# A change to a kernel

A Trainium2 kernel in Tile for eight cores. Each change is traced through the code before it is run; then its result is given, and at the end why.

## The inputs

From the reference program:

~~~python
kernel_name = 'mk_seq_postln_d1_jaxref_r4_c0add1'
~~~

The reference program's inputs, by name, type and shape, before any split over the cores:

~~~text
L0_attn_x: bfloat16 [4, 2048, 256]
L0_attn_A: bfloat16 [16, 16]
L0_attn_B: bfloat16 [16, 256]
L0_attn_C: bfloat16 [256, 16]
L0_attn_D: bfloat16 [256, 256]
L0_attn_gamma: bfloat16 [256]
L0_attn_beta: bfloat16 [256]
L0_ffn_w_gate: bfloat16 [704, 256]
L0_ffn_w_up: bfloat16 [704, 256]
L0_ffn_w_down: bfloat16 [256, 704]
~~~

## The kernel

This version passes the check below.

~~~python
import ml_dtypes
import numpy as np
from concourse import mybir
from concourse.libnrt import PhysicalAddress, get_dma_mask_from_physical, logical_to_physical_core_id
BF, F32, FP16, I16, U32 = mybir.dt.bfloat16, mybir.dt.float32, mybir.dt.float16, mybir.dt.int16, mybir.dt.uint32
ALU, ACT, ET = mybir.AluOpType, mybir.ActivationFunctionType, mybir.EngineType
AX = mybir.AxisListType
MAGIC = 1.5 * 2.0**32
PIECES = [(0, 1), (2, 3), (4, 5), (6,), (7,)]
EPS = 1e-5
K14 = 2.0**14
ORDER = """
W:11 t2i t1i t1a t3i c1:1 tx:0 q1:1 cr c1:2 xT:0 tx:1 mask q1:2 puh c1:4 xT:1 tx:2 gf pul t2b pG c2:1 tx:3 Gp q2:1 xT:2 rh c2:2 e:0 xT:3 q2:2 gam e:1
pY0 tvh e:2 mn c2:4 e:3 t3b tvl pm w1a Y0 snd c3:1 pYo rhr w1b q3:1 w1c la c3:2 w2a w1p pb pYp w2b q3:2 bb w2c c3:4 lb Y1:1:1 pC q3:4 vb lc w2p Y1:3
w1e pS Y1:0:1 pD Cre tws w1f Y1:2 w1g c3:8 pZ Dp:1 w2e q3:8 w2f p3 Y2 w1t w2g P3 Dp:0 W:1 car w2t w1x Eb W:1 xm:0 Sm:0 w2x attn:0 xe:0 wsm xm:1 Sm:1
v1:0 bc xm:2 r1:0 xm:3 t3:0 amx:0 v2:0 W:1 attn:1 xe:2 r2:0 xe:1 v1:1 rk:0 xn:0 r1:1 xs1:0 xs2:0 t3:1 xs4:0 v2:1 W:8 attn:2 wcr xs5:0 wcs r2:1 cx:0:1
wc:3:1 wc:2 pt:0 xe:3 v1:2 xqT:0 amx:1 r1:2 xn:1 wc:1 gate:0 rk:1 t3:2 xs1:1 v2:2 attn:3 xs2:1 amx:2 silu:0 r2:2 wc:5 up:0 xs4:1 xn:2:1 v1:3 rk:2 xs5:1
wc:4 r1:3 xs1:2 cx:1:1 upe:0 xs2:2 pt:1 t3:3 mul:0 v2:3 attn:4 xs4:2 xqT:1 r2:3 amh:0 up:1 v1:4 xs5:2 hs1:0 xn:3 r1:4 amx:3 gate:1 upe:1 hs2:0 cx:2
t3:4 silu:1 hs3:0 rk:3 pt:2 attn:5 xs1:3 xqT:2 hs4:0 wc:0:1 xs2:3 ch:0 mul:1 gate:2 v2:4 xs4:3 v1:5 amh:1 up:2 silu:2 xs5:3 r1:5 ph:0 amx:4 upe:2 hs1:1
r2:4 t3:5 hT:0 hs2:1 cx:3 attn:6 mul:2 rk:4 v2:5 hs3:1 pt:3 down:0 r2:5 v1:6 xs1:4 hs4:1 xqT:3 amh:2 ch:1 xn:4 up:3 v3:0 xs2:4 rk:5:1 hs1:2 xn:5 xs4:4
gate:3 hs2:2 upe:3 r1:6 xs5:4 hs3:2 ph:1 r3:0 silu:3 t3:6 cx:4 hs4:2 fin:0 attn:7 amx:5 hT:1 mul:3 ch:2 pt:4 xs1:5 down:1 amh:3 v1:7 v2:6 xs2:5 xqT:4
amx:6 r2:6 ph:2 v3:1 hs1:3 xs4:5 up:4 xn:6:1 hT:2 r3:1 rk:6:1 xs5:5 hs2:3 gate:4 cx:5 xs1:6 fin:1 hs3:3 upe:4 send:0 xs2:6 pt:5 down:2 hs4:3 r1:7
xqT:5:1 silu:4 xs4:6 ch:3 t3:7 mul:4 gate:5 v2:7 xs5:6 v3:2 amh:4 up:5 silu:5 r3:2 cx:6:1 r2:7 hs1:4 upe:5 pt:6 hs2:4 ph:3 rk:7 xqT:6:1 fin:2 hs3:4
up:6 hT:3 amx:7 hs4:4 down:3 mul:5 xn:7 ch:4 upe:6 xs1:7 amh:5 gate:6 v3:3 xs2:7 hs1:5 r3:3 xs4:7 ph:4 silu:6 hs2:5 xs5:7 hs3:5 fin:3 cx:7 hT:4 hs4:5
send:1 mul:6 pt:7 down:4 ch:5 xqT:7 amh:6 up:7 v3:4 hs1:6 hs2:6 r3:4 ph:5 upe:7 hs3:6 gate:7 hT:5:1 fin:4 hs4:6 silu:7 down:5 ch:6:1 mul:7 ph:6 v3:5
amh:7 hT:6 r3:5 hs1:7 fin:5 hs2:7 send:2 W:7 down:6 hs3:7 hs4:7 ch:7:1 v3:6 r3:6 W:3 ph:7 fin:6 hT:7:1 send:3 W:3 down:7 v3:7 r3:7 fin:7 send:4
""".split()
def input_shard_spec():
    return {"L0_attn_x": (("core_a", "core_b"), "hbm", None)}
def _consts():
    mask = np.zeros((128, 8), dtype=np.float32)
    for p in range(128):
        mask[p, 7 - p // 16] = 1.0
    return np.concatenate([np.eye(128, dtype=np.float32), mask], axis=1).astype(ml_dtypes.bfloat16)
def kernel(tc, ins, outs):
    nc = tc.nc
    x, out = ins["L0_attn_x"], outs[0]
    A, B, C, D = (ins["L0_attn_" + k] for k in "ABCD")
    gamma, beta = ins["L0_attn_gamma"], ins["L0_attn_beta"]
    wg, wu, wd = ins["L0_ffn_w_gate"], ins["L0_ffn_w_up"], ins["L0_ffn_w_down"]
    outv = out[:, :, :].rearrange("b s h -> (b s) h").rearrange("(r c j) h -> c r j h", r=8, c=128, j=8)
    dcst = nc.inline_tensor(_consts(), name="cst")
    V, S, P, T, SP = nc.vector, nc.scalar, nc.gpsimd, nc.tensor, nc.sync
    rt2 = 16.0 * EPS**0.5
    tr = logical_to_physical_core_id
    NP = len(PIECES)
    PJ = {j: (q, p.index(j)) for q, p in enumerate(PIECES) for j in p}
    with (
        tc.sbuf_pool(name="sb", bufs=1) as sb,
        tc.sbuf_pool(name="wk", bufs=4) as wk,
        tc.psum_pool(name="ps", bufs=1) as ps,
    ):
        wtile = sb.tile([128, 512], BF, name="wtile")
        T1 = sb.tile([128, 10, 16], F32, name="T1")
        T2 = sb.tile([128, 10, 16], F32, name="T2")
        Ag = sb.tile([128, 9, 16], F32, name="Ag")
        Vg = sb.tile([128, 4, 16], F32, name="Vg")
        Lst = sb.tile([128, 2, 4, 32], BF, name="Lst")
        Vb = sb.tile([128, 3, 16], BF, name="Vb")
        Bn = sb.tile([128, 256], BF, name="Bn")
        PU = sb.tile([128, 9, 16], BF, name="PU")
        TV = sb.tile([128, 16, 16], BF, name="TV")
        TW = sb.tile([128, 11, 16], BF, name="TW")
        P3 = sb.tile([128, 128], BF, name="P3")
        TA = sb.tile([128, 128], BF, name="TA")
        Y0 = sb.tile([128, 256], BF, name="Y0")
        Y1 = sb.tile([128, 256], BF, name="Y1")
        Y2 = sb.tile([128, 256], BF, name="Y2")
        Mn = sb.tile([128, 2, 256], BF, name="Mn")
        rhs2 = sb.tile([128, 2, 512], BF, name="rhs2")
        Gp = sb.tile([128, 2, 240], BF, name="Gp")
        def zero(ap):
            V.memset(ap.bitcast(U32), 0)
        V.memset(wtile[:], 0.0)
        V.memset(Bn[:], 0.0)
        V.memset(T1[:], 0.0)
        V.memset(T2[:], 0.0)
        V.memset(Ag[:], 0.0)
        V.memset(Vg[:], 0.0)
        AU = sb.tile([16, 2, 16], BF, name="AU")
        Cn = sb.tile([128, 2, 16], BF, name="Cn")
        gb = sb.tile([128, 2, 2], BF, name="gb")
        Dn = sb.tile([128, 2, 256], BF, name="Dn")
        cst = sb.tile([128, 136], BF, name="cst")
        ident = cst[:, 0:128]
        xt = sb.tile([128, 8, 256], BF, name="xt")
        xv = x[0, :, :].rearrange("(c j) h -> c j h", j=8)
        with nc.allow_non_contiguous_dma("small"):
            SP.dma_start(out=AU[:, 0, :], in_=A[:, :])
            P.dma_start(out=AU[:, 1, :], in_=A[:, :].rearrange("n m -> m n"))
            P.dma_start(out=Bn[0:16, :], in_=B[:, :])
            P.dma_start(out=Cn[:], in_=C[:, :].rearrange("(k p) n -> p k n", p=128))
        S.dma_start(out=cst[:], in_=dcst[:, :])
        for j in (0, 2, 4, 6):
            SP.dma_start(out=xt[:, j : j + 2, :], in_=xv[:, j : j + 2, :])
        with nc.allow_non_contiguous_dma("small"):
            SP.dma_start(out=gb[:, :, 0:1], in_=gamma[:].rearrange("(k p o) -> p k o", p=128, o=1))
            SP.dma_start(out=gb[:, :, 1:2], in_=beta[:].rearrange("(k p o) -> p k o", p=128, o=1))
        pid = SP.partition_id()
        wgu_in = sb.tile([88, 512], BF, name="wgu_in")
        for g, w in ((0, wg), (1, wu)):
            src = w[:, :].rearrange("(q b f e) h -> q f b e h", q=2, b=22, f=4, e=4)
            SP.dma_start(out=wgu_in[:, g * 256 : g * 256 + 256], in_=src[pid // 4, pid % 4, :, :, :])
        wd_in = sb.tile([64, 352], BF, name="wd_in")
        srcd = wd[:, :].rearrange("(b r e) (q i) -> r q b e i", b=16, r=8, e=2, q=2)
        SP.dma_start(out=Dn[:], in_=D[:, :].rearrange("(k p) h -> p k h", p=128))
        for q in range(2):
            SP.dma_start(out=wd_in[32 * q : 32 * q + 32, :], in_=srcd[pid, q, :, :, :])
        wall = sb.tile([128, 8, 556], BF, name="wall")
        wsend = sb.tile([128, 556], BF, name="wsend")
        back = sb.tile([16, 128], BF, name="back")
        gath = [sb.tile([128, 8, len(p), 256], BF, name=f"g{q}") for q, p in enumerate(PIECES)]
        outt = [sb.tile([128, len(p), 256], BF, name=f"outt{q}") for q, p in enumerate(PIECES)]
        mhalf = sb.tile([128, 1], F32, name="mhalf")
        ebias = sb.tile([128, 1], F32, name="ebias")
        t3 = sb.tile([128, 8, 257], BF, name="t3")
        r2all = sb.tile([128, 8], F32, name="r2all")
        xn = sb.tile([128, 8, 256], BF, name="xn")
        k14 = sb.tile([128, 1], F32, name="k14")
        xT = sb.tile([128, 8, 2, 128], BF, name="xT")
        Gam = sb.tile([128, 2, 256], BF, name="Gam")
        gf = sb.tile([128, 2, 1], F32, name="gf")
        bb = sb.tile([128, 256], BF, name="bb")
        Cr = sb.tile([128, 2, 8, 16], BF, name="Cr")
        Dp = sb.tile([128, 2, 512], BF, name="Dp")
        Crep = sb.tile([128, 512], BF, name="Crep")
        mask = sb.tile([128, 8, 128], BF, name="mask")
        xc = sb.tile([128, 8, 256], F32, name="xc")
        dum = sb.tile([128, 1], F32, name="dum")
        wmean = sb.tile([128, 6], F32, name="wmean")
        wdc = sb.tile([128, 6, 256], BF, name="wdc")
        Eb = sb.tile([128, 128], BF, name="Eb")
        Sm = [sb.tile([128, 4, 128], BF, name=f"Sm{i}") for i in range(2)]
        qgu = sb.tile([88, 512], BF, name="qgu")
        qd = sb.tile([64, 352], BF, name="qd")
        minv = 0xBB80BB80
        V.memset(rhs2[:, :, 0:256].bitcast(U32), minv)
        V.memset(Mn[:].bitcast(U32), minv)
        V.memset(Gp[:, :, 128:240], 0.0)
        for t in (PU, TV, Lst, Vb, TW, P3, TA, Y0, Y1, Y2):
            V.memset(t[:], 0.0)
        V.memset(wsend[:, 480:544], 0.0)
        V.memset(mhalf[:], -0.5)
        V.memset(ebias[:], EPS**0.5 / 16.0)
        V.memset(t3[:, :, 256:257], rt2)
        V.memset(k14[:], K14 / 6.0)
        S.activation(dum[:], wtile[:, 0:1], ACT.Silu)
        with tc.collective(
            replica_groups=[list(range(8))],
            shared_outs=[wall[:], Y0[:], back[:]] + [g[:] for g in gath],
            sems=NP + 2,
        ) as cc, tc.manual_schedule(engines={ET.PE, ET.DVE, ET.Activation, ET.Pool}):
            sw, se = cc.sems[NP], cc.sems[NP + 1]
            F = {}
            st = [dict() for _ in range(8)]
            G = {}
            def reg(name):
                def deco(f):
                    F[name] = f
                    return f
                return deco
            def mmul(o, l, r, start, stop, **kw):
                T.matmul(o, lhsT=l, rhs=r, start=start, stop=stop, **kw)
            @reg("W")
            def _(n):
                pw = ps.tile([128, 256], F32, name="pwarm", tag="pt")
                for _ in range(n):
                    mmul(pw[:], wtile[:, 0:128], wtile[:, 0:256], True, True)
            @reg("tx")
            def _(i):
                px = G[f"pxt{i}"] = ps.tile([128, 2, 2, 128], BF, name=f"pxt{i}", tag=("pa", "ph", "gate", "up")[i])
                for j in (2 * i, 2 * i + 1):
                    for kt in range(2):
                        T.transpose(px[:, j - 2 * i, kt, :], xt[:, j, 128 * kt : 128 * kt + 128], ident)
            @reg("xT")
            def _(i):
                S.copy(xT[:, 2 * i : 2 * i + 2, :, :], G[f"pxt{i}"][:])
            tabs = {1: (T1, 8), 2: (T2, 8)}
            def chain(t):
                tab, n = tabs[t]
                @reg(f"c{t}")
                def _(a):
                    pp = G[f"pp{t}{a}"] = ps.tile([16, a + 1, 16], F32, name=f"pp{a}", tag="pd")
                    mmul(pp[:, 0, :], tab[:, n + 1 - a, :], tab[:, n - a, :], True, True)
                    mmul(pp[:, 1:, :], tab[:, n - a, :], tab[:, n + 1 - a : n + 1, :], True, True)
                @reg(f"q{t}")
                def _(a):
                    V.tensor_copy(tab[0:16, n - 2 * a : n - a + 1, :], G[f"pp{t}{a}"][0:16])
            for t in (1, 2):
                chain(t)
            def small(n, name="pps"):
                return ps.tile([16, n, 16], F32, name=name, tag="pd")
            @reg("c3")
            def _(a):
                i = {1: 0, 2: 1, 4: 2, 8: 3}[a]
                if a == 8:
                    pp = G["pp38"] = small(1)
                    mmul(pp[:, 0, :], Vg[:, 3, :], Ag[:, 8, :], True, True)
                    return
                pp = G[f"pp3{a}"] = small(a + 1)
                mmul(pp[:, 0, :], Ag[:, a, :], Vg[:, i, :], True, True)
                mmul(pp[:, 1:, :], Vg[:, i, :], Ag[:, 1 : a + 1, :], True, True)
            @reg("q3")
            def _(a):
                pp = G[f"pp3{a}"]
                if a == 1 or a == 2:
                    V.tensor_copy(Vg[0:16, a, :], pp[:, 0, :])
                    V.tensor_copy(Ag[0:16, a + 1 : 2 * a + 1, :], pp[:, 1:, :])
                elif a == 4:
                    S.copy(Vg[0:16, 3, :], pp[:, 0, :])
                    S.copy(Ag[0:16, 8, :], pp[:, 4, :])
                else:
                    V.tensor_copy(TA[0:16, 0:16], pp[:, 0, :])
            @reg("t3i")
            def _():
                V.tensor_copy(Ag[0:16, 0, :], ident[0:16, 0:16])
                V.tensor_copy(Vb[0:16, 0, :], ident[0:16, 0:16])
            @reg("la")
            def _():
                P.tensor_copy(Lst[0:16, 0, 0:3, 0:16], Ag[0:16, 0:3, :])
            @reg("lb")
            def _():
                P.tensor_copy(Lst[0:16, 0, 3, 0:16], Ag[0:16, 3, :])
                P.tensor_copy(Lst[0:16, 1, 0, 0:16], Ag[0:16, 4, :])
                P.tensor_copy(Vb[0:16, 1, :], Vg[0:16, 2, :])
            F["lc"] = lambda: V.tensor_copy(Lst[0:16, 1, 1:4, 0:16], G["pp34"][:, 1:4, :])
            F["vb"] = lambda: V.tensor_copy(Vb[0:16, 2, :], G["pp34"][:, 0, :])
            @reg("pS")
            def _():
                pS = G["pS"] = ps.tile([128, 4, 16], F32, name="pS", tag="pd")
                mmul(pS[:, 0:3, :], Lst[:, 0, :, :], Vb[:], True, True)
                mmul(pS[:, 3, :], Lst[:, 1, :, :], Vb[:, 2, :], True, True)
            F["tws"] = lambda: V.tensor_copy(TW[:, 0:4, :], G["pS"][:])
            F["t1i"] = lambda: V.tensor_copy(T1[0:16, 9, :], ident[0:16, 0:16])
            F["t1a"] = lambda: V.tensor_copy(T1[0:16, 7:9, :], AU[:])
            F["t2i"] = lambda: V.tensor_copy(T2[0:16, 9, :], ident[0:16, 0:16])
            F["puh"] = lambda: V.tensor_copy(PU[0:16, 4:9, :], T1[0:16, 5:10, :])
            F["pul"] = lambda: V.tensor_copy(PU[0:16, 0:4, :], G["pp14"][0:16, 1:5, :])
            F["t2b"] = lambda: V.tensor_copy(T2[0:16, 7:9, :], G["pp14"][0:16, 0:2, :])
            F["tvh"] = lambda: V.tensor_copy(TV[0:16, 4:9, :], T2[0:16, 5:10, :])
            F["tvl"] = lambda: V.tensor_copy(TV[0:16, 0:4, :], G["pp24"][0:16, 1:5, :])
            @reg("t3b")
            def _():
                V.tensor_copy(Vg[0:16, 0, :], G["pp24"][0:16, 1, :])
                V.tensor_copy(Ag[0:16, 1, :], G["pp24"][0:16, 0, :])
            @reg("p3")
            def _():
                G["p3"] = ps.tile([128, 128], F32, name="p3", tag="pd")
                mmul(G["p3"][:], TA[:], PU[:, 1:9, :], True, True)
            F["P3"] = lambda: S.copy(P3[0:16, :], G["p3"][0:16])
            @reg("rh")
            def _():
                idp = ident.rearrange("p (b e) -> p e b", e=16)
                for kt in range(2):
                    V.tensor_scalar(
                        rhs2[:, kt, 0:256].rearrange("p (e b) -> p e b", e=16)[:, :, 8 * kt : 8 * kt + 8], idp, 1.0, -1.0 / 256, ALU.mult, ALU.add
                    )
            @reg("mn")
            def _():
                for kt in range(2):
                    V.tensor_scalar(Mn[:, kt, 128 * kt : 128 * kt + 128], ident, 1.0, -1.0 / 256, ALU.mult, ALU.add)
            F["gf"] = lambda: P.tensor_copy(gf[:], gb[:, :, 0:1])
            F["mask"] = lambda: P.tensor_copy(mask[:], cst[:, 128:136].unsqueeze(2).broadcast_to([128, 8, 128]))
            @reg("cr")
            def _():
                for kt in range(2):
                    P.tensor_copy(Cr[:, kt, :, :], Cn[:, kt, :].unsqueeze(1).broadcast_to([128, 8, 16]))
            @reg("gam")
            def _():
                for kt in range(2):
                    V.tensor_scalar(Gam[:, kt, :], rhs2[:, kt, 0:256], gf[:, kt, :], None, ALU.mult)
            @reg("pG")
            def _():
                G["pG"] = ps.tile([128, 2, 128], F32, name="pG", tag="pa")
                for kt in range(2):
                    mmul(G["pG"][:, kt, :], Bn[:, 128 * kt : 128 * kt + 128], PU[:, 1:9, :], True, True)
            F["Gp"] = lambda: S.copy(Gp[:, :, 0:128], G["pG"][:])
            @reg("pm")
            def _():
                G["pm"] = ps.tile([128, 2, 256], F32, name="pm", tag="pa")
                for ot in range(2):
                    for kt in range(2):
                        mmul(G["pm"][:, ot, :], Mn[:, kt, 128 * ot : 128 * ot + 128], Gam[:, kt, :], kt == 0, kt == 1)
            F["rhr"] = lambda: S.copy(rhs2[:, :, 256:512], G["pm"][:])
            @reg("pb")
            def _():
                G["pb"] = ps.tile([128, 256], F32, name="pb", tag="pa")
                for kt in range(2):
                    mmul(G["pb"][:], gb[:, kt, 1:2].broadcast_to([128, 128]), rhs2[:, kt, 0:256], kt == 0, kt == 1)
            F["bb"] = lambda: S.copy(bb[:], G["pb"][:])
            @reg("pC")
            def _():
                G["pC"] = ps.tile([128, 512], F32, name="pC", tag="pa")
                for kt in range(2):
                    mmul(G["pC"][:], Cr[:, kt, :, :], rhs2[:, kt, :], kt == 0, kt == 1)
            F["Cre"] = lambda: S.copy(Crep[:], G["pC"][:])
            @reg("pD")
            def _():
                G["pD"] = ps.tile([128, 2, 512], F32, name="pD", tag="up")
                for ht in range(2):
                    for kt in range(2):
                        mmul(G["pD"][:, ht, :], Dn[:, kt, 128 * ht : 128 * ht + 128], rhs2[:, kt, :], kt == 0, kt == 1)
            F["Dp"] = lambda ht: S.copy(Dp[:, ht, :], G["pD"][:, ht, :])
            @reg("e")
            def _(q):
                if q == 0:
                    G["pE"] = ps.tile([128, 128], F32, name="pE", tag="ph")
                for i in (2 * q, 2 * q + 1):
                    for kt in range(2):
                        mmul(G["pE"][:], Gp[:, kt, 16 * i : 16 * i + 128], xT[:, i, kt, :], i == 0 and kt == 0, i == 7 and kt == 1)
            F["Y0"] = lambda: S.copy(Y0[0:16, 128:256], G["pE"][0:16, :])
            @reg("snd")
            def _():
                for arm in tc.SwitchCoreId([ET.Pool]):
                    rank = arm.logical % 8
                    peer = tr(arm.logical ^ 1, arm.node_id_4, trn_type="TRN2")
                    ppa = PhysicalAddress.from_phys(peer, node_id=arm.node_id_4)
                    cc.remote_dma(
                        Y0[0:16, 0:128] if rank % 2 == 0 else back[:], Y0[0:16, 128:256], remote_sem=se, pid=ppa.pnc, routing_id=ppa.rid,
                        dma_engine_mask=get_dma_mask_from_physical(arm.pa.phys, peer),
                    )
                    cc.wait_inc(
                        se, bin(get_dma_mask_from_physical(peer, arm.pa.phys)).count("1"),
                        acquire=[Y0[0:16, 0:128] if rank % 2 else back[:]], expected_ns=2000,
                    )
            @reg("pY0")
            def _():
                G["pYZ"] = ps.tile([128, 2, 512], F32, name="pYZ", tag="gate")
                G["pY"], G["pZ"] = G["pYZ"][:, 0, 0:256], G["pYZ"][:, 1, 0:256]
                mmul(G["pY"], wtile[:, 0:128], wtile[:, 0:256], True, False, skip_group_check=True)
            @reg("pYo")
            def _():
                for m in range(8):
                    mmul(G["pY"][:, 128 + m : 256], TV[:, 8 - m : 16 - m, :], Y0[:, 128 : 256 - m], False, False, skip_group_check=True)
            @reg("pYp")
            def _():
                for m in range(8):
                    mmul(G["pY"][:, m : 128 + m], TV[:, 8 - m : 16 - m, :], Y0[:, 0:128], False, m == 7, skip_group_check=True)
            F["Y1"] = lambda g, d=0: (V.tensor_copy if d else S.copy)(Y1[32 * g : 32 * g + 16, 8 * g : 256], G["pY"][0:16, 0 : 256 - 8 * g])
            @reg("pZ")
            def _():
                for i in range(4):
                    mmul(G["pZ"][:, 32 * i : 256], TW[:, i : i + 8, :], Y1[:, 0 : 256 - 32 * i], i == 0, i == 3, skip_group_check=True)
            F["Y2"] = lambda: S.copy(Y2[0:16, :], G["pZ"][0:16])
            @reg("car")
            def _():
                mmul(G["pE"][:], PU[:, 0:8, :], Y2[:, 127:255], False, True, skip_group_check=True)
                mmul(G["pE"][:, 1:128], P3[:], Y2[:, 0:127], False, True, skip_group_check=True)
            F["Eb"] = lambda: V.tensor_copy(Eb[:], G["pE"][:])
            F["Sm"] = lambda i: V.tensor_tensor(Sm[i][:], Eb[:].unsqueeze(1).broadcast_to([128, 4, 128]), mask[:, 4 * i : 4 * i + 4, :], ALU.mult)
            @reg("xm")
            def _(i):
                if f"px{i // 2}" not in G:
                    G[f"px{i // 2}"] = ps.tile([128, 2, 2, 256], F32, name="pxc", tag="up" if i < 2 else "gate")
                px = G[f"px{i // 2}"]
                for k in range(2):
                    for kt in range(2):
                        mmul(px[:, i % 2, k, :], xT[:, 2 * i + k, kt, :], rhs2[:, kt, 0:256], kt == 0, kt == 1)
            F["xe"] = lambda i: V.tensor_tensor(
                xc[:, 2 * i : 2 * i + 2, :], G[f"px{i // 2}"][:, i % 2, :, :], bb[:].unsqueeze(1).broadcast_to([128, 2, 256]), ALU.add
            )
            def weights(name, w, p, n):
                nb, w3 = n // 16, w.rearrange("p (b e) -> p b e", e=16)
                am = sb.tile([p, nb], F32, name=name + "am")
                f = sb.tile([p, nb], F32, name=name + "f")
                t = sb.tile([p, n], FP16, name=name + "t")
                ti = t[:].bitcast(I16)
                F[name + "a"] = lambda: V.tensor_reduce(am[:], w3, axis=AX.X, op=ALU.max, apply_absolute_value=True)
                F[name + "b"] = lambda: V.tensor_scalar(am[:], am[:], K14 / 6.0, 1e-12 * K14, ALU.mult, ALU.max)
                F[name + "c"] = lambda: V.reciprocal(f[:], am[:])
                F[name + "p"] = lambda: P.tensor_tensor(
                    t[:].rearrange("p (b e) -> p b e", e=16), w3, f[:].unsqueeze(2).broadcast_to([p, nb, 16]), ALU.mult
                )
                F[name + "e"] = lambda: V.tensor_scalar(ti, ti, 255.0, None, ALU.add)
                F[name + "f"] = lambda: V.tensor_scalar(ti, ti, -512, None, ALU.bitwise_and)
                return am, t
            am1, tq1 = weights("w1", wgu_in[:], 88, 512)
            am2, tq2 = weights("w2", wd_in[:], 64, 352)
            @reg("w1g")
            def _():
                for g in range(2):
                    V.tensor_tensor(
                        qgu[:, 256 * g : 256 * g + 256].rearrange("p (e b) -> p b e", e=16),
                        tq1[:, 256 * g : 256 * g + 256].rearrange("p (b e) -> p b e", e=16),
                        am1[:, 16 * g : 16 * g + 16].unsqueeze(2).broadcast_to([88, 16, 16]), ALU.mult,
                    )
            F["w2g"] = lambda: V.tensor_tensor(
                qd[:].rearrange("p (e b) -> p b e", e=16), tq2[:].rearrange("p (b e) -> p b e", e=16),
                am2[:].unsqueeze(2).broadcast_to([64, 22, 16]), ALU.mult,
            )
            @reg("w1t")
            def _():
                G["pw"] = ps.tile([128, 544], BF, name="pw", tag="pa")
                for kt in range(2):
                    for g in range(2):
                        o = (kt * 2 + g) * 88
                        T.transpose(G["pw"][:, o : o + 88], qgu[:, g * 256 + kt * 128 : g * 256 + kt * 128 + 128], ident[0:88, 0:88])
            F["w1x"] = lambda: S.copy(
                wsend[:, 0:352].rearrange("p (a e b) -> p a e b", a=4, e=4),
                G["pw"][:, 0:352].rearrange("p (a b e) -> p a e b", a=4, e=4),
            )
            @reg("w2t")
            def _():
                for k in range(3):
                    kn = 128 if k < 2 else 96
                    T.transpose(G["pw"][0:kn, 352 + 64 * k : 416 + 64 * k], qd[:, k * 128 : k * 128 + kn], ident[0:64, 0:64])
            @reg("w2x")
            def _():
                for k in range(3):
                    kn = 128 if k < 2 else 96
                    o = 352 + 64 * k
                    S.copy(
                        wsend[0:kn, o : o + 64].rearrange("p (q e b) -> p q e b", q=2, e=2),
                        G["pw"][0:kn, o : o + 64].rearrange("p (q b e) -> p q e b", q=2, e=2),
                    )
            F["wsm"] = lambda: V.tensor_reduce(
                wsend[:, 544:556].bitcast(F32), wsend[:, 352:544].rearrange("p (a i) -> p a i", a=6), axis=AX.X, op=ALU.add
            )
            @reg("bc")
            def _():
                cc.remote_dma_broadcast_einops(wall[:], wsend[:], remote_sem=sw, repeat="R p f -> S p R f")
                cc.wait_inc(sw, 16, acquire=[wall[:]], expected_ns=4000)
            F["wcr"] = lambda: V.tensor_reduce(
                wmean[:], wall[:, :, 544:556].bitcast(F32).rearrange("p r a -> p a r"), axis=AX.X, op=ALU.add
            )
            F["wcs"] = lambda: V.tensor_scalar(wmean[:], wmean[:], -1.0 / 256, None, ALU.mult)
            @reg("wc")
            def _(a, d=0):
                o = wdc[:, a, :].rearrange("p (r i) -> p r i", r=8)
                w = wall[:, :, 352 + 32 * a : 384 + 32 * a]
                if d:
                    S.activation(o, w, ACT.Identity, bias=wmean[:, a : a + 1])
                else:
                    V.tensor_scalar(o, w, wmean[:, a : a + 1], None, ALU.add)
            KT = [(q, k, 128 if k < 2 else 96) for q in range(2) for k in range(3)]
            R4 = "p (q e b) -> p q e b"
            R3 = "p (e b) -> p e b"
            BC = [128, 2, 16, 22]
            @reg("attn")
            def _(j):
                pa = st[j]["pa"] = ps.tile([128, 512], F32, name="pa", tag="pa")
                mmul(pa[:], xT[:, j, 0, :], Dp[:, 0, :], True, False)
                mmul(pa[:], xT[:, j, 1, :], Dp[:, 1, :], False, False)
                mmul(pa[:], Sm[j // 4][:, j % 4, :], Crep[:], False, True)
            @reg("v1")
            def _(j):
                junk = wk.tile([128, 257], BF, name="junk")
                v = st[j]["v1"] = wk.tile([128, 1], F32, name="v1")
                S.activation(junk[:, 0:256], st[j]["pa"][:, 0:256], ACT.Square, scale=1.0 / 16, bias=ebias[:], accum_out=v[:])
            @reg("r1")
            def _(j):
                r = st[j]["r1"] = wk.tile([128, 1], F32, name="r1")
                P.tensor_tensor(r[:], st[j]["v1"][:], mhalf[:], ALU.pow)
            @reg("t3")
            def _(j):
                V.scalar_tensor_tensor(t3[:, j, 0:256], st[j]["pa"][:, 256:512], st[j]["r1"][:], xc[:, j, :], ALU.mult, ALU.add)
            @reg("v2")
            def _(j):
                junk = wk.tile([128, 257], BF, name="junk")
                v = st[j]["v2"] = wk.tile([128, 1], F32, name="v2")
                S.activation(junk[:], t3[:, j, :], ACT.Square, scale=1.0 / 16, accum_out=v[:])
            @reg("r2")
            def _(j):
                P.tensor_tensor(r2all[:, j : j + 1], st[j]["v2"][:], mhalf[:], ALU.pow)
            @reg("amx")
            def _(j):
                am = st[j]["am"] = wk.tile([128, 16], F32, name="am")
                V.tensor_reduce(am[:], t3[:, j, 0:256].rearrange("p (e b) -> p b e", e=16), axis=AX.X, op=ALU.max, apply_absolute_value=True)
            @reg("rk")
            def _(j, d=0):
                r = st[j]["rk"] = wk.tile([128, 1], F32, name="rk")
                (V if d else P).tensor_tensor(r[:], r2all[:, j : j + 1], k14[:], ALU.mult)
            @reg("xn")
            def _(j, d=0):
                if d:
                    V.tensor_scalar(xn[:, j, :], t3[:, j, 0:256], r2all[:, j : j + 1], None, ALU.mult)
                else:
                    S.activation(xn[:, j, :], t3[:, j, 0:256], ACT.Copy, scale=r2all[:, j : j + 1])
            @reg("xs1")
            def _(j):
                V.tensor_scalar(st[j]["am"][:], st[j]["am"][:], st[j]["rk"][:], 1e-12 * K14, ALU.mult, ALU.max)
            @reg("xs2")
            def _(j):
                f = st[j]["f"] = wk.tile([128, 16], BF, name="f")
                with nc.allow_low_precision("scale as bf16"):
                    V.reciprocal(f[:], st[j]["am"][:])
            @reg("xs4")
            def _(j):
                scale_bf(j, "cx", st[j]["am"][:])
                tq = st[j]["tq"] = wk.tile([128, 256], FP16, name="tq")
                V.tensor_tensor(
                    tq[:].rearrange(R3, e=16), xn[:, j, :].rearrange(R3, e=16), st[j]["f"][:].unsqueeze(1).broadcast_to([128, 16, 16]), ALU.mult
                )
            @reg("xs5")
            def _(j):
                ti = st[j]["tq"][:].bitcast(I16)
                V.tensor_scalar(ti, ti, MAGIC, -MAGIC, ALU.add, ALU.add)
            def scale_bf(j, name, am):
                if f"{name}:{j}:1" in ORDER:
                    ab = st[j][name] = wk.tile(list(am.shape), BF, name=name + "s")
                    V.tensor_copy(ab[:], am)
            def dequant(j, d, name, am, n, view, dst, src, bc):
                o = st[j][dst] = wk.tile([128, n], BF, name=dst)
                am = st[j][name][:] if d else am
                (V if d else P).tensor_tensor(view(o[:]), view(src), am.unsqueeze(bc[0]).broadcast_to(bc[1]), ALU.mult)
            F["cx"] = lambda j, d=0: dequant(
                j, d, "cx", st[j]["am"][:], 256, lambda a: a.rearrange(R3, e=16), "xq", st[j]["tq"][:], (1, [128, 16, 16])
            )
            @reg("pt")
            def _(j):
                p_ = st[j]["pt"] = ps.tile([128, 2, 128], BF, name="pt", tag="pt")
                for kt in range(2):
                    T.transpose(p_[:, kt, :], st[j]["xq"][:, 128 * kt : 128 * kt + 128], ident)
            @reg("xqT")
            def _(j, d=0):
                t = st[j]["xqT"] = wk.tile([128, 2, 128], BF, name="xqT")
                (V.tensor_copy if d else S.copy)(t[:], st[j]["pt"][:])
            def gu(j, g, tag):
                pp = st[j][tag] = ps.tile([128, 2, 512], F32, name="p" + tag, tag=tag)
                for kt in range(2):
                    for b in range(2):
                        o = kt * 176 + g * 88
                        mmul(pp[:, b, 0:352], st[j]["xqT"][:, kt, :], wall[:, 4 * b : 4 * b + 4, o : o + 88], kt == 0, kt == 1)
            F["gate"] = lambda j: gu(j, 0, "gate")
            F["up"] = lambda j: gu(j, 1, "up")
            @reg("silu")
            def _(j):
                sg = st[j]["sg"] = wk.tile([128, 2, 352], BF, name="sg")
                S.activation(sg[:], st[j]["gate"][:, :, 0:352], ACT.Silu)
            @reg("upe")
            def _(j):
                su = st[j]["su"] = wk.tile([128, 2, 352], BF, name="su")
                S.copy(su[:], st[j]["up"][:, :, 0:352])
            @reg("mul")
            def _(j):
                h = st[j]["h"] = wk.tile([128, 704], BF, name="h")
                V.tensor_tensor(h[:], st[j]["su"][:].rearrange("p q b -> p (q b)"), st[j]["sg"][:].rearrange("p q b -> p (q b)"), ALU.mult)
            @reg("amh")
            def _(j):
                am = st[j]["am2"] = wk.tile([128, 2, 22], F32, name="am2")
                V.tensor_reduce(am[:], st[j]["h"][:].rearrange("p (q e b) -> p q b e", q=2, e=16), axis=AX.X, op=ALU.max, apply_absolute_value=True)
            @reg("hs1")
            def _(j):
                V.tensor_scalar(st[j]["am2"][:], st[j]["am2"][:], K14 / 6.0, 1e-12 * K14, ALU.mult, ALU.max)
            @reg("hs2")
            def _(j):
                f = st[j]["f2"] = wk.tile([128, 2, 22], BF, name="f2")
                with nc.allow_low_precision("scale as bf16"):
                    V.reciprocal(f[:], st[j]["am2"][:])
            @reg("hs3")
            def _(j):
                scale_bf(j, "ch", st[j]["am2"][:])
                hq = st[j]["hq"] = wk.tile([128, 704], FP16, name="hq")
                V.tensor_tensor(
                    hq[:].rearrange(R4, q=2, e=16), st[j]["h"][:].rearrange(R4, q=2, e=16), st[j]["f2"][:].unsqueeze(2).broadcast_to(BC), ALU.mult
                )
            @reg("hs4")
            def _(j):
                ti = st[j]["hq"][:].bitcast(I16)
                V.tensor_scalar(ti, ti, MAGIC, -MAGIC, ALU.add, ALU.add)
            F["ch"] = lambda j, d=0: dequant(
                j, d, "ch", st[j]["am2"][:], 704, lambda a: a.rearrange(R4, q=2, e=16), "hd", st[j]["hq"][:], (2, BC)
            )
            @reg("ph")
            def _(j):
                p_ = st[j]["ph"] = ps.tile([128, 2, 3, 128], BF, name="ph", tag="ph")
                for q, k, kn in KT:
                    T.transpose(p_[0:kn, q, k, :], st[j]["hd"][:, q * 352 + k * 128 : q * 352 + k * 128 + kn], ident)
            @reg("hT")
            def _(j, d=0):
                t, p_ = wk.tile([128, 2, 3, 128], BF, name="hT"), st[j]["ph"]
                st[j]["hT"] = t
                cp = V.tensor_copy if d else S.copy
                cp(t[:, :, 0:2, :], p_[:, :, 0:2, :])
                cp(t[0:96, :, 2, :], p_[0:96, :, 2, :])
            @reg("down")
            def _(j):
                pd = st[j]["pd"] = ps.tile([128, 256], F32, name="pd", tag="pd")
                mmul(pd[:], ident, xn[:, j, :], True, False)
                for i, (q, k, kn) in enumerate(KT):
                    mmul(pd[:], st[j]["hT"][0:kn, q, k, :], wdc[0:kn, 2 * k + q, :], False, i == 5)
            @reg("v3")
            def _(j):
                junk = wk.tile([128, 257], BF, name="junk")
                v = st[j]["v3"] = wk.tile([128, 1], F32, name="v3")
                S.activation(junk[:, 0:256], st[j]["pd"][:], ACT.Square, scale=1.0 / 16, bias=ebias[:], accum_out=v[:])
            @reg("r3")
            def _(j):
                r = st[j]["r3"] = wk.tile([128, 1], F32, name="r3")
                P.tensor_tensor(r[:], st[j]["v3"][:], mhalf[:], ALU.pow)
            @reg("fin")
            def _(j):
                q, k = PJ[j]
                S.activation(
                    outt[q][:, k, :].rearrange("p (b e) -> p e b", e=16), st[j]["pd"][:].rearrange(R3, e=16), ACT.Copy, scale=st[j]["r3"][:]
                )
            @reg("send")
            def _(q):
                js = slice(PIECES[q][0], PIECES[q][-1] + 1)
                for arm in tc.SwitchCoreId([ET.Pool, ET.SP]):
                    rank = arm.logical % 8
                    base = arm.logical - rank
                    root = tr(base, arm.node_id_4, trn_type="TRN2")
                    rpa = PhysicalAddress.from_phys(root, node_id=arm.node_id_4)
                    if rank == 0:
                        incs = 0
                        for r in range(1, 8):
                            ph_ = tr(base + r, arm.node_id_4, trn_type="TRN2")
                            incs += bin(get_dma_mask_from_physical(ph_, root)).count("1")
                        SP.dma_start(out=outv[:, 0, js, :], in_=outt[q][:])
                        cc.wait_inc(cc.sems[q], incs, acquire=[gath[q][:]])
                        SP.dma_start(out=outv[:, 1:8, js, :], in_=gath[q][:, 1:8, :, :])
                    else:
                        cc.remote_dma(
                            gath[q][:, rank, :, :], outt[q][:], remote_sem=cc.sems[q], pid=rpa.pnc, routing_id=rpa.rid,
                            dma_engine_mask=get_dma_mask_from_physical(arm.pa.phys, root),
                        )
            for item in ORDER:
                name, *idx = item.split(":")
                F[name](*map(int, idx))
~~~

## The check

Each version is built for the chip and then run in the instruction-level simulator with its race detector on. The run must end, and the outputs must be finite and agree with the reference within bounds. A version can fail by a data race, a semaphore race, a deadlock, NaN or inf, wrong values, a read of memory that it has not written, or a refusal by the build. The simulator fills memory that was never written with NaN and refuses most reads of bytes that still belong to an earlier tile. Tile gives a tile its slot at its first write; tiles of one tag take their slots in the order in which the code first writes them, while other ready work may be reordered; a deadlock over slots is found when the kernel is built.

## Change 1, to the kernel above

~~~diff
--- before.py
+++ after.py
@@ -15,15 +15,16 @@
 w1e pS Y1:0:1 pD Cre tws w1f Y1:2 w1g c3:8 pZ Dp:1 w2e q3:8 w2f p3 Y2 w1t w2g P3 Dp:0 W:1 car w2t w1x Eb W:1 xm:0 Sm:0 w2x attn:0 xe:0 wsm xm:1 Sm:1
 v1:0 bc xm:2 r1:0 xm:3 t3:0 amx:0 v2:0 W:1 attn:1 xe:2 r2:0 xe:1 v1:1 rk:0 xn:0 r1:1 xs1:0 xs2:0 t3:1 xs4:0 v2:1 W:8 attn:2 wcr xs5:0 wcs r2:1 cx:0:1
 wc:3:1 wc:2 pt:0 xe:3 v1:2 xqT:0 amx:1 r1:2 xn:1 wc:1 gate:0 rk:1 t3:2 xs1:1 v2:2 attn:3 xs2:1 amx:2 silu:0 r2:2 wc:5 up:0 xs4:1 xn:2:1 v1:3 rk:2 xs5:1
-wc:4 r1:3 xs1:2 cx:1:1 upe:0 xs2:2 pt:1 t3:3 mul:0 v2:3 attn:4 xs4:2 xqT:1 r2:3 amh:0 up:1 v1:4 xs5:2 hs1:0 xn:3 r1:4 amx:3 gate:1 upe:1 hs2:0 cx:2
-t3:4 silu:1 hs3:0 rk:3 pt:2 attn:5 xs1:3 xqT:2 hs4:0 wc:0:1 xs2:3 ch:0 mul:1 gate:2 v2:4 xs4:3 v1:5 amh:1 up:2 silu:2 xs5:3 r1:5 ph:0 amx:4 upe:2 hs1:1
-r2:4 t3:5 hT:0 hs2:1 cx:3 attn:6 mul:2 rk:4 v2:5 hs3:1 pt:3 down:0 r2:5 v1:6 xs1:4 hs4:1 xqT:3 amh:2 ch:1 xn:4 up:3 v3:0 xs2:4 rk:5:1 hs1:2 xn:5 xs4:4
-gate:3 hs2:2 upe:3 r1:6 xs5:4 hs3:2 ph:1 r3:0 silu:3 t3:6 cx:4 hs4:2 fin:0 attn:7 amx:5 hT:1 mul:3 ch:2 pt:4 xs1:5 down:1 amh:3 v1:7 v2:6 xs2:5 xqT:4
-amx:6 r2:6 ph:2 v3:1 hs1:3 xs4:5 up:4 xn:6:1 hT:2 r3:1 rk:6:1 xs5:5 hs2:3 gate:4 cx:5 xs1:6 fin:1 hs3:3 upe:4 send:0 xs2:6 pt:5 down:2 hs4:3 r1:7
-xqT:5:1 silu:4 xs4:6 ch:3 t3:7 mul:4 gate:5 v2:7 xs5:6 v3:2 amh:4 up:5 silu:5 r3:2 cx:6:1 r2:7 hs1:4 upe:5 pt:6 hs2:4 ph:3 rk:7 xqT:6:1 fin:2 hs3:4
-up:6 hT:3 amx:7 hs4:4 down:3 mul:5 xn:7 ch:4 upe:6 xs1:7 amh:5 gate:6 v3:3 xs2:7 hs1:5 r3:3 xs4:7 ph:4 silu:6 hs2:5 xs5:7 hs3:5 fin:3 cx:7 hT:4 hs4:5
-send:1 mul:6 pt:7 down:4 ch:5 xqT:7 amh:6 up:7 v3:4 hs1:6 hs2:6 r3:4 ph:5 upe:7 hs3:6 gate:7 hT:5:1 fin:4 hs4:6 silu:7 down:5 ch:6:1 mul:7 ph:6 v3:5
-amh:7 hT:6 r3:5 hs1:7 fin:5 hs2:7 send:2 W:7 down:6 hs3:7 hs4:7 ch:7:1 v3:6 r3:6 W:3 ph:7 fin:6 hT:7:1 send:3 W:3 down:7 v3:7 r3:7 fin:7 send:4
+wc:4 r1:3 xs1:2:1 cx:1:1 upe:0 xs2:2 pt:1 t3:3 mul:0 v2:3 attn:4 xs4:2 xqT:1 r2:3 amt:0 amh:0 up:1 v1:4 xs5:2 hs1:0 xn:3 r1:4 amx:3 gate:1 upe:1 hs2:0
+cx:2 t3:4 silu:1 hs3:0 rk:3 pt:2 attn:5 xs1:3 xqT:2 hs4:0 wc:0:1 xs2:3 ch:0 mul:1 gate:2 v2:4 xs4:3 v1:5 amt:1 amh:1 up:2 silu:2 xs5:3 r1:5 ph:0 amx:4
+upe:2 hs1:1 r2:4 t3:5 hT:0 hs2:1 cx:3 attn:6 mul:2 rk:4 v2:5 hs3:1 pt:3 down:0 r2:5 v1:6 xs1:4 hs4:1 xqT:3 amt:2:1 amh:2 ch:1 xn:4 up:3 v3:0 xs2:4
+rk:5:1 hs1:2:1 xn:5 xs4:4 gate:3 hs2:2 upe:3 r1:6 xs5:4 hs3:2 ph:1 r3:0 silu:3 t3:6 cx:4 hs4:2 fin:0 attn:7 amx:5 hT:1 mul:3 ch:2 pt:4 xs1:5:1 down:1
+amt:3 amh:3 v1:7 v2:6 xs2:5 xqT:4 amx:6 r2:6 ph:2 v3:1 hs1:3 xs4:5 up:4 xn:6:1 hT:2 r3:1 rk:6:1 xs5:5 hs2:3 gate:4 cx:5 xs1:6 fin:1 hs3:3 upe:4 send:0
+xs2:6 pt:5 down:2 hs4:3 r1:7 xqT:5:1 silu:4 xs4:6 ch:3 t3:7 mul:4 gate:5 v2:7 xs5:6 v3:2 amt:4:1 amh:4 up:5 silu:5 r3:2 cx:6:1 r2:7 hs1:4:1 upe:5 pt:6
+hs2:4 ph:3 rk:7 xqT:6:1 fin:2 hs3:4 up:6 hT:3 amx:7 hs4:4 down:3 mul:5 xn:7 ch:4 upe:6 xs1:7 amt:5 amh:5 gate:6 v3:3 xs2:7 hs1:5 r3:3 xs4:7 ph:4 silu:6
+hs2:5 xs5:7 hs3:5 fin:3 cx:7 hT:4 hs4:5 send:1 mul:6 pt:7 down:4 ch:5 xqT:7 amt:6 amh:6 up:7 v3:4 hs1:6 hs2:6 r3:4 ph:5 upe:7 hs3:6 gate:7 hT:5:1 fin:4
+hs4:6 silu:7 down:5 ch:6:1 mul:7 ph:6 v3:5 amt:7 amh:7 hT:6 r3:5 hs1:7 fin:5 hs2:7 send:2 W:7 down:6 hs3:7 hs4:7 ch:7:1 v3:6 r3:6 W:3 ph:7 fin:6 hT:7:1
+send:3 W:3 down:7 v3:7 r3:7 fin:7 send:4
 """.split()
 def input_shard_spec():
     return {"L0_attn_x": (("core_a", "core_b"), "hbm", None)}
@@ -477,8 +478,8 @@
                 else:
                     S.activation(xn[:, j, :], t3[:, j, 0:256], ACT.Copy, scale=r2all[:, j : j + 1])
             @reg("xs1")
-            def _(j):
-                V.tensor_scalar(st[j]["am"][:], st[j]["am"][:], st[j]["rk"][:], 1e-12 * K14, ALU.mult, ALU.max)
+            def _(j, d=0):
+                (P if d else V).tensor_scalar(st[j]["am"][:], st[j]["am"][:], st[j]["rk"][:], 1e-12 * K14, ALU.mult, ALU.max)
             @reg("xs2")
             def _(j):
                 f = st[j]["f"] = wk.tile([128, 16], BF, name="f")
@@ -535,13 +536,20 @@
             def _(j):
                 h = st[j]["h"] = wk.tile([128, 704], BF, name="h")
                 V.tensor_tensor(h[:], st[j]["su"][:].rearrange("p q b -> p (q b)"), st[j]["sg"][:].rearrange("p q b -> p (q b)"), ALU.mult)
+            @reg("amt")
+            def _(j, d=0):
+                if d:
+                    m = st[j]["amt"] = wk.tile([128, 2, 8, 22], BF, name="amt")
+                    h = st[j]["h"][:].rearrange(R4, q=2, e=16)
+                    P.tensor_tensor(m[:], h[:, :, 0:8, :], h[:, :, 8:16, :], ALU.abs_max)
             @reg("amh")
             def _(j):
                 am = st[j]["am2"] = wk.tile([128, 2, 22], F32, name="am2")
-                V.tensor_reduce(am[:], st[j]["h"][:].rearrange("p (q e b) -> p q b e", q=2, e=16), axis=AX.X, op=ALU.max, apply_absolute_value=True)
+                src = st[j]["amt"][:].rearrange("p q e b -> p q b e") if "amt" in st[j] else st[j]["h"][:].rearrange("p (q e b) -> p q b e", q=2, e=16)
+                V.tensor_reduce(am[:], src, axis=AX.X, op=ALU.max, apply_absolute_value=True)
             @reg("hs1")
-            def _(j):
-                V.tensor_scalar(st[j]["am2"][:], st[j]["am2"][:], K14 / 6.0, 1e-12 * K14, ALU.mult, ALU.max)
+            def _(j, d=0):
+                (P if d else V).tensor_scalar(st[j]["am2"][:], st[j]["am2"][:], K14 / 6.0, 1e-12 * K14, ALU.mult, ALU.max)
             @reg("hs2")
             def _(j):
                 f = st[j]["f2"] = wk.tile([128, 2, 22], BF, name="f2")
~~~

### Trace

1. The diff, in order.
- ORDER: the lines from `wc:4` on are re-wrapped. `amt:j` is inserted before each `amh:j`, as `amt:2:1` and `amt:4:1` for two tokens and without a flag for the other six. `xs1:2`, `xs1:5`, `hs1:2` and `hs1:4` gain `:1`.
- `xs1`: takes `d=0` and uses Pool when d is set. It touches `am` [128,16] F32 and `rk` [128,1] F32.
- `amt`: new. With d set it allocates wk tag `amt`, [128,2,8,22] BF, and Pool writes it from two halves of `h`.
- `amh`: the source is `amt` where present, else `h`. The output `am2` is unchanged.
- `hs1`: takes `d=0` and uses Pool when d is set, in place on `am2` [128,2,22] F32.
- No PSUM tile, semaphore, DMA or collective line changes.

2. ORDER: does the re-wrap lose or move a token? From the first changed line, `wc:4 r1:3 xs1:2:1 cx:1:1 upe:0 xs2:2 pt:1 t3:3 mul:0 ... r2:3 amt:0 amh:0` is the old sequence plus the inserts. A middle stretch, `xs1:4 hs4:1 xqT:3 amt:2:1 amh:2 ch:1 xn:4 up:3 v3:0 xs2:4 rk:5:1 hs1:2:1 xn:5 xs4:4 gate:3`, also matches the old one. The tail `hT:7:1 send:3 W:3 down:7 v3:7 r3:7 fin:7 send:4` matches. The dispatcher `F[name](*map(int, idx))` gives `F["amt"](0)` and `F["amt"](2, 1)`, and both fit `def _(j, d=0)`. With d=0, `amt` emits nothing.

3. Does a changed flag disturb `if f"{name}:{j}:1" in ORDER`? The names tested are `cx` and `ch`. Tokens `cx:0:1`, `cx:1:1`, `cx:6:1`, `ch:6:1` and `ch:7:1` all remain, and no new token bears either prefix. The bf16 scale copies therefore exist exactly where `dequant` asks for `st[j][name]`.

4. `xs1:2:1`: is every operand written before Pool reads it? `amx:2` writes `am` on DVE in the line before, and `rk:2` writes `rk` on Pool in that same line. Then `P.tensor_scalar(am, am, rk, 1e-12*K14, mult, max)` updates `am` in place. `xs2:2` (DVE `reciprocal`) and `xs4:2` read it later. Tile tracks these by access history and makes the semaphores across engines.
For j=5, `rk:5:1` runs on DVE and `amx:5` on DVE, both earlier in ORDER than `xs1:5:1`; `xs2:5` follows.
The Pool-to-Pool pair `rk:2` then `xs1:2` warrants the GPSIMD warning: the Trainium skill's GPSIMD page says that consecutive Pool instructions are no barrier between the eight cores, a hazard when one core reads partitions another wrote. Here both instructions go partition by partition from partition 0, so core k reads only partitions 16k to 16k+15, which it wrote itself. Tile would also see the RAW dependency. This closes.

5. Is that operand form legal on Pool? `am`, `rk` and the output are all SBUF and F32, with none in PSUM, which Pool cannot reach. The scalar is a [128,1] operand at F32 and the second is an immediate. `mult` and `max` are ordinary ALU operations; Pool already runs `mult` and `pow` through `tensor_tensor` here. The arithmetic is the same product and clamp, so no value should move beyond rounding, even if that.

6. `amt`: do the shapes agree? `h` is [128,704] and 704 = 2·16·22. `R4`, with q=2, e=16, gives [128,2,16,22]. The slices `[:, :, 0:8, :]` and `[:, :, 8:16, :]` are each [128,2,8,22], equal to `m`. In elements, the first slice covers 0..175 and 352..527, and the second 176..351 and 528..703. Together they cover all 704 elements, each once. All three operands are unit-step BF in SBUF starting at partition 0. `R4` is defined above `attn`, before the closure runs.

7. Does the two-level maximum equal the old one? For each (q,b), the old reduce took max |h| over 16 values of e. The new path takes `abs_max` of e and e+8, giving 8 values, then `tensor_reduce` over `"p q e b -> p q b e"` with X = e, of length 8, still with `apply_absolute_value=True`. Were `abs_max` to leave a sign, the second absolute value would remove it. Each chosen value is already a bf16, so writing it as BF rounds nothing. `am2` comes out [128,2,22], equal bit for bit. Whether Pool's table carries `abs_max` is not something the Trainium skill says; no printed line refuses it. This stays as a residual doubt, not a finding.

8. Does `amh` choose the right source? `"amt" in st[j]` looks in the dict for j. `amt:2:1` sets it for j=2 and `amt:4:1` for j=4, both immediately before `amh`. For j=0, 1, 3, 5, 6, 7 the key is absent and `h` is reduced as before. No stale tile can be picked, because each j has its own dict.

9. `h` lifetime: Pool is a new reader of `h[2]` and `h[4]`. Tag `h` has 4 slots. `mul:6` is the first write that reuses `h[2]`'s slot, and it waits on every accessor's release, Pool's `amt:2` included. `amt:2` stands far ahead of it in ORDER. Tag `amt` is allocated only twice against 4 slots, so it never waits for one.

10. `hs1:2:1` and `hs1:4:1`: `amh:2` (DVE) writes `am2`, then Pool scales it in place, then `hs2:2` (DVE) reads it, followed by `hs3:2` and `ch:2` (Pool). For j=4 the sequence is `amh:4`, `hs1:4:1`, `hs2:4`, `ch:4`. Each dependency runs forward in ORDER.

11. Can in-order Pool form a cycle? The neighbours of `amt:2` on Pool are `r2:5` before and `ch:1` after; `amt:2` waits on `mul:2`, which is earlier. Around `xs1:2:1` stand `r1:3` and `r2:3`; around `hs1:4:1` stand `r2:7` and `rk:7`. Around `xs1:5:1` stand `ch:2` before and `r2:6` after. Every wait, data or slot, points to an earlier token, so the schedule stays a topological order. The Pool part of `send:0` comes after `hs1:2:1` and waits on nothing new.

12. Space: `amt` adds 2·8·22·2 = 704 bytes a slot, 2816 bytes over 4 slots. This is small growth; the largest standing buffers, `gath` at 32768 bytes and `wall` at 8896, leave the rest well under about 208 KiB.

13. Weighing: the riskiest new access is Pool's read of `h` through `abs_max`. Its ordering is closed by `mul:2` preceding `amt:2:1`, with Tile's tracked dependency, and its value by the second absolute maximum in `amh`. The remaining risk is a build refusal of `abs_max` or the pointer-scalar form on Pool, which no printed line supports. The forecast is a pass.

Verdict before the run: it passes the check (chance of passing: 83 in 100).

### Result

The version was refused by the build.

~~~text
AssertionError: tensor_tensor on nc.gpsimd: abs_max with in0 dt.bfloat16, in1 dt.bfloat16 and out dt.bfloat16 has no Pool-engine datapath: with a floating-point out the Pool engine runs only pow, or add, subtract and mult on floating-point inputs (neuron-cc: NCC_IBIR766 "the Pool engine only supports pow/add/subtract/mult for float TensorTensor", or NCC_IXCG966 / NCC_IXCG083 when in0 is a 32- or 64-bit integer); use nc.vector.tensor_tensor
~~~

## Trying a fix

The message says that a `tensor_tensor` on `nc.gpsimd` with `abs_max`, bfloat16 inputs and a bfloat16 out has no Pool datapath: with a floating-point out only pow, add, subtract and mult run there. The one call that fits is the new `P.tensor_tensor(m[:], h[:, :, 0:8, :], h[:, :, 8:16, :], ALU.abs_max)`, where `m` and `h` are BF. `amt:0` and `amt:1` emit nothing, so `amt:2:1` reaches it first, and `amt:4:1` would repeat it. The other Pool `tensor_tensor` calls use mult or pow. This try looks for an engine that folds by magnitude. None of Pool's four operations gives that maximum exactly, so the fold moves to Vector, which the message names. The two-level maximum and the Pool forms of `xs1` and `hs1` stay.

~~~diff
--- before.py
+++ after.py
@@ -542,5 +542,5 @@
                     m = st[j]["amt"] = wk.tile([128, 2, 8, 22], BF, name="amt")
                     h = st[j]["h"][:].rearrange(R4, q=2, e=16)
-                    P.tensor_tensor(m[:], h[:, :, 0:8, :], h[:, :, 8:16, :], ALU.abs_max)
+                    V.tensor_tensor(m[:], h[:, :, 0:8, :], h[:, :, 8:16, :], ALU.abs_max)
             @reg("amh")
             def _(j):
~~~

The refused combination disappears at both flagged tokens. On Vector, `mul`, the fold and `amh` run in ORDER, with Tile tracking their tiles, and the maximum over 16 magnitudes is unchanged. Space stays at 2816 bytes for tag `amt`. What the refusal may hide is the Pool `tensor_scalar` in `hs1`; `xs1:2:1`, with the same mult and max, stands before `amt:2:1` and likely was accepted already. A pass is likely. Chance of passing: 88 in 100.

The patched version stopped with an error in the simulator.

~~~text
concourse.bass_interp.WorkerFailure: Worker process crashed during simulation: 1 (exit code 1), 2 (exit code 1), 3 (exit code 1), 4 (exit code 1), 5 (exit code 1), 6 (exit code 1), 7 (exit code 1), 8 (exit code 1)
Worker 1 raised NotImplementedError: DVE TensorTensor out=[dt.bfloat16@amt_1762_set:[[352, 128], [1, 352]]] in=[dt.bfloat16@h_1734_set:[[704, 128], [352, 2], [1, 176]], dt.bfloat16@h_1734_set+176:[[704, 128], [352, 2], [1, 176]]] op=AluOpType.abs_max  update:S[DVE_88]++1 layer=timed_kernel: abs_max has no VectorE implementation on trn2 (neuron-cc rejects it); use GpSimd
(The other workers' errors are in this exception's `raised`, and on stderr.)
~~~

### A second try, on top of the first

The first refusal is gone: the version built. The patch fell short, since the operation has no Vector form either. The new message says that `abs_max` in a DVE TensorTensor has no implementation on trn2, with the two 176-element-per-q halves of `h` as inputs and `amt` as output. That is the line moved to `V`, first reached at `amt:2:1`. Its advice to use GpSimd meets the build's refusal for a floating-point out. Neither engine folds by magnitude in one `tensor_tensor`, so this repair takes the sign off first. A repair can clear bit 15 of each bf16 through an I16 view, by the `bitwise_and` form that the weight path's `f` step uses, and then take a plain `max` of the halves. That keeps the fold and its exact values.

~~~diff
--- before.py
+++ after.py
@@ -541,6 +541,8 @@
                 if d:
                     m = st[j]["amt"] = wk.tile([128, 2, 8, 22], BF, name="amt")
-                    h = st[j]["h"][:].rearrange(R4, q=2, e=16)
-                    V.tensor_tensor(m[:], h[:, :, 0:8, :], h[:, :, 8:16, :], ALU.abs_max)
+                    hm = wk.tile([128, 704], BF, name="hm")
+                    V.tensor_scalar(hm[:].bitcast(I16), st[j]["h"][:].bitcast(I16), 32767, None, ALU.bitwise_and)
+                    h = hm[:].rearrange(R4, q=2, e=16)
+                    V.tensor_tensor(m[:], h[:, :, 0:8, :], h[:, :, 8:16, :], ALU.max)
             @reg("amh")
             def _(j):
~~~

The mask 32767 leaves each bf16's magnitude, so `max` of the halves followed by `amh` gives the same `am2`. Both operations stay on Vector, where Tile tracks `hm`. Tag `hm` adds 1408 bytes a slot, 5632 over four, and is written only twice, so no slot wait arises. Left over are the Pool `tensor_scalar` calls in `xs1` and `hs1`: the build took them, but their run in the simulator may not have been reached. A pass is more likely than not. Chance of passing: 86 in 100.

The patched version passed the check.

The run confirms that the sign-cleared fold, the shorter reduce and the four flagged Pool `tensor_scalar` calls pass together; the patched version was not run on a chip. The patch cures the fault for the check: neither flagged token emits `abs_max` now. It gives up the fold's place on Pool, and Vector runs a mask and a `max` before the reduce for j=2 and j=4.

## Why change 1 failed

One rule refuses the change, and a second one stopped the first try; both come from the messages. With a floating-point output, a Pool `tensor_tensor` runs only `pow`, or `add`, `subtract` and `mult` on floating-point inputs. A Vector `tensor_tensor` on trn2 has no `abs_max` either, though the build used by the check lets it through. Before the change, `amh` took the magnitude inside `V.tensor_reduce` with `apply_absolute_value=True`, so no two-input operation had to supply it.

On a chip. The build refuses this version, so no program exists and nothing reaches a chip.

The trace in hindsight. Step 7 went wrong. It asked the right question and closed it with "no printed line refuses it. This stays as a residual doubt, not a finding". Step 13 named the refusal of `abs_max` as a remaining risk and still forecast a pass. Missing evidence was taken as permission.

The printed code gave a hint only: the other Pool `tensor_tensor` calls use `ALU.pow` or `ALU.mult`, and every max stands on `V` or in the new Pool `tensor_scalar`. The rule itself had to be known.

The first try took the build message's "use nc.vector.tensor_tensor" as proof that Vector has the operation, and the simulator refused it. The simulator's "use GpSimd" leads back to the first refusal. Advice in a message has to be tested against the operation and dtypes at hand. Step 7's arithmetic of the two-level maximum holds for the patched version as well.

Step 5 called `mult` and `max` ordinary because Pool already runs `mult` and `pow` through `tensor_tensor`. That carries one instruction form's list over to another. The patched version passes with the Pool `tensor_scalar` form, but the reason given did not show it.

Step 4 named `xs4:2` as a later reader of `am`. `scale_bf` copies `am` only where `cx:j:1` is in ORDER, and `cx:2` has no flag, so `xs4:2` reads `f` and the second reader of `am` is `cx:2` on Pool. That read is also later in ORDER and stays within the same partitions, so the ordering argument holds.

To carry over. When a change adds an elementwise operation, check the ALU operation against the engine, the dtypes and that exact instruction: a Pool `tensor_tensor` with a floating-point output is limited to `pow`, or `add`, `subtract` and `mult` on floating-point inputs, and a Vector `tensor_tensor` has no `abs_max` on trn2, while Pool `tensor_scalar` with `mult` and `max` passed in this kernel. A message's advice to use another engine needs the same check.
